# A change to a kernel

A Trainium2 kernel in Tile for eight cores. Each change is traced through the code before it is run; then its result is given, and at the end why.

## The inputs

From the reference program:

~~~python
kernel_name = 'mk_adaln_d1_jaxref_r4_eddf33'
~~~

The reference program's inputs, by name, type and shape, before any split over the cores:

~~~text
L0_attn_x: bfloat16 [16, 1024, 256]
L0_attn_q_w: bfloat16 [256, 256]
L0_attn_q_b: bfloat16 [256]
L0_attn_k_w: bfloat16 [256, 256]
L0_attn_k_b: bfloat16 [256]
L0_attn_v_w: bfloat16 [256, 256]
L0_attn_v_b: bfloat16 [256]
L0_attn_o_w: bfloat16 [256, 256]
L0_attn_o_b: bfloat16 [256]
L0_ffn_w_gate: bfloat16 [704, 256]
L0_ffn_w_up: bfloat16 [704, 256]
L0_ffn_w_down: bfloat16 [256, 704]
L0_c: bfloat16 [16, 256]
L0_wmod: bfloat16 [256, 1536]
~~~

## The kernel

This version passes the check below.

~~~python
import numpy as np
import concourse.bass as bass
import concourse.tile as tile
from concourse import mybir
from contextlib import ExitStack
F32 = mybir.dt.float32
BF = mybir.dt.bfloat16
F16 = mybir.dt.float16
I32 = mybir.dt.int32
I16 = mybir.dt.int16
ACT = mybir.ActivationFunctionType
OP = mybir.AluOpType
X = mybir.AxisListType.X
D, H, HD, S, I = 256, 16, 16, 1024, 704
CR = 63
def input_shard_spec():
    ax = ("core_a", "core_b", "hbm")
    return {
        "L0_attn_x": (ax, None, None),
        "L0_c": (ax, None),
        "L0_ffn_w_gate": (ax, None),
        "L0_ffn_w_up": (ax, None),
        "L0_ffn_w_down": (ax, None),
    }
def _consts(nc):
    slopes = np.array([(2.0 ** -0.5) * (2.0 ** -0.5) ** i for i in range(H)], np.float32)
    pos = np.arange(S, dtype=np.float32)
    ali = slopes[:, None] * pos[None, :]
    hi = ali.astype(np.float16)
    lo = (ali - hi.astype(np.float32)).astype(np.float16)
    kaug = np.zeros((2, 2, 16, 8, 512), np.float16)
    qaug = np.zeros((2, 16, 8, 512), np.float16)
    for h in range(H):
        for c in range(2):
            kaug[c, h % 2, 0, h // 2] = hi[h, 512 * c:512 * c + 512]
            kaug[c, h % 2, 1, h // 2] = lo[h, 512 * c:512 * c + 512]
            kaug[c, h % 2, 15, h // 2] = 1.0
        qaug[h % 2, 0, h // 2] = 1.0
        qaug[h % 2, 1, h // 2] = 1.0
    p = np.arange(64)[:, None]
    f = np.arange(128)[None, :]
    B = -60000.0
    msk = np.stack([np.where(f > p, B, 0.0), np.where(f > p + 64, B, 0.0),
                    np.where(p > f, B, 0.0), np.where(p + 64 > f, B, 0.0)], 1)
    msk = np.concatenate([msk, msk], 0).astype(np.float16)
    i64 = np.concatenate([np.eye(64), np.eye(64)], 0).astype(np.float16)
    c = {}
    c["kaug"] = nc.inline_tensor(kaug, name="c_kaug")
    c["qaug"] = nc.inline_tensor(qaug, name="c_qaug")
    c["msk"] = nc.inline_tensor(msk, name="c_msk")
    c["i64"] = nc.inline_tensor(i64, name="c_i64")
    c["id32"] = nc.inline_tensor(np.eye(128, dtype=np.float32), name="c_id32")
    c["id16"] = nc.inline_tensor(np.eye(128, dtype=np.float16), name="c_id16")
    c["nid16"] = nc.inline_tensor((-np.eye(128)).astype(np.float16), name="c_nid16")
    return c
def kernel(tc, ins, outs):
    nc = tc.nc
    V, G, A, PE, SP = nc.vector, nc.gpsimd, nc.scalar, nc.tensor, nc.sync
    consts = _consts(nc)
    x_in, c_in = ins["L0_attn_x"], ins["L0_c"]
    out = outs[0]
    with ExitStack() as es:
        cp = es.enter_context(tc.sbuf_pool(name="const", bufs=1))
        bp = es.enter_context(tc.sbuf_pool(name="batch", bufs=2))
        wp = es.enter_context(tc.sbuf_pool(name="work", bufs=2))
        pp = es.enter_context(tc.sbuf_pool(name="pexp", bufs=6))
        stp = es.enter_context(tc.psum_pool(name="st", bufs=3))
        op = es.enter_context(tc.psum_pool(name="acc", bufs=1))
        xp = es.enter_context(tc.psum_pool(name="mxp", bufs=1))
        mp = es.enter_context(tc.psum_pool(name="misc", bufs=2))
        def ps(shape, dt=F32):
            return mp.tile(shape, dt, name="mps", tag="mps")
        cs = cp.tile([2, D], BF, name="cs")
        SP.dma_start(cs[:], c_in[:, :])
        xs = []
        for b in range(2):
            xt = cp.tile([128, 8, D], BF, name=f"xt{b}")
            xs.append(xt)
        def load_x(b, q):
            SP.dma_start(xs[b][:, 4 * q:4 * q + 4, :], x_in[b, 512 * q:512 * q + 512, :].rearrange("(t p) f -> p t f", p=128))
        load_x(0, 0)
        wm = cp.tile([128, 2, 6 * D], BF, name="wm")
        A.dma_start(wm[:], ins["L0_wmod"].rearrange("(k p) f -> p k f", p=128))
        id32 = cp.tile([128, 128], F32, name="id32")
        id16 = cp.tile([128, 128], F16, name="id16")
        nid16 = cp.tile([128, 128], F16, name="nid16")
        msk = cp.tile([128, 4, 128], F16, name="msk")
        i64 = cp.tile([128, 64], F16, name="i64")
        A.dma_start(id32[:], consts["id32"][:, :])
        SP.dma_start(id16[:], consts["id16"][:, :])
        wns = {}
        for nm in ("k", "q", "v", "o"):
            wn = wp.tile([128, 2, D], BF, name="wn", bufs=2)
            (A if nm in "qk" else SP).dma_start(wn[:], ins[f"L0_attn_{nm}_w"].rearrange("(k p) f -> p k f", p=128))
            wns[nm] = wn
        bcol = cp.tile([128, 3, 2], BF, name="bcol")
        for i, nm in enumerate(("q", "k", "v")):
            SP.dma_start(bcol[:, i, :], ins[f"L0_attn_{nm}_b"].rearrange("(k p) -> p k", p=128))
        SP.dma_start(nid16[:], consts["nid16"][:, :])
        SP.dma_start(msk[:], consts["msk"][:, :, :])
        SP.dma_start(i64[:], consts["i64"][:, :])
        idb = cp.tile([128, 128], BF, name="idb")
        V.tensor_copy(idb[:], id16[:])
        zero = cp.tile([128, 136], F16, name="zero")
        V.memset(zero[:], 0.0)
        QA, KA, VA = {}, {}, {}
        def alloc_attn(b, c):
            qa = bp.tile([128, 8, 512], F16, name="QA", bufs=2)
            ka = bp.tile([128, 8, 512], F16, name="KA", bufs=3)
            va = bp.tile([128, 4, H, HD + 1], F16, name="VA", bufs=4)
            for j in range(2):
                SP.dma_start(qa[64 * j + 48:64 * j + 64, :, :], consts["qaug"][j, :, :, :])
                SP.dma_start(ka[64 * j + 48:64 * j + 64, :, :], consts["kaug"][c, j, :, :, :])
            G.memset(va[:, :, :, HD:HD + 1], 1.0)
            QA[b, c], KA[b, c], VA[b, c] = qa, ka, va
        ct = cp.tile([2, D], F32, name="ct")
        A.activation(ct[:], cs[:], ACT.Tanh, scale=0.5)
        V.scalar_tensor_tensor(ct[:], ct[:], 1.0, cs[:], op0=OP.add, op1=OP.mult)
        c2 = ct
        V.tensor_scalar(c2[:], ct[:], 128.0, None, op0=OP.mult)
        sT = cp.tile([128, 2, 2], F32, name="sT")
        p0 = ps([128, 2, 2])
        for k in range(2):
            PE.transpose(p0[:, k, :], c2[:, 128 * k:128 * k + 128], id32[0:2, 0:2])
        V.tensor_copy(sT[:], p0[:])
        sH = cp.tile([128, 2, 2], F16, name="sH")
        sL = cp.tile([128, 2, 2], F16, name="sL")
        V.tensor_copy(sH[:], sT[:])
        V.tensor_sub(sL[:], sT[:], sH[:])
        modT = cp.tile([128, 4, 2], F32, name="modT")
        for m in range(4):
            p0 = ps([128, 2])
            n = 0
            for k in range(2):
                for s_ in (sH, sL):
                    PE.matmul(p0[:], lhsT=wm[:, k, 128 * m:128 * m + 128], rhs=s_[:, k, :], start=n == 0, stop=n == 3)
                    n += 1
            V.tensor_scalar(modT[:, m, :], p0[:], 1.0 / 256, 1.0 if m >= 2 else 0.0, op0=OP.mult, op1=OP.add)
        ones = cp.tile([128, 128], F16, name="ones")
        V.memset(ones[:], 1.0)
        wT = {}
        def load_wT(nm):
            t = cp.tile([128, 2, D], BF, name=f"w{nm}T")
            p0 = ps([128, 2, D], BF)
            for k in range(2):
                for m in range(2):
                    PE.transpose(p0[:, k, 128 * m:128 * m + 128], wns[nm][:, m, 128 * k:128 * k + 128], idb[:])
            if nm == "q":
                A.activation(t[:], p0[:], ACT.Copy, scale=0.25)
            else:
                A.activation(t[:], p0[:], ACT.Copy)
            wT[nm] = t
        for nm in ("k", "q", "v"):
            load_wT(nm)
        bc32 = cp.tile([128, 3, 2], F32, name="bc32")
        V.tensor_copy(bc32[:], bcol[:])
        V.tensor_scalar(bc32[:, 0, :], bcol[:, 0, :], 0.25, None, op0=OP.mult)
        def ln_acc(mv, tiles, a, e):
            for i in range(a, e):
                st6 = wp.tile([128, 6], F32, name="st6", bufs=4)
                V.bn_stats(st6[:], tiles[i])
                V.bn_aggr(mv[:, i, :], st6[:])
        def ln_fin(mv, nt):
            v = wp.tile([128, 4], F32, name="lnv")
            y = wp.tile([128, 4], F32, name="lny")
            a = wp.tile([128, 4], F32, name="lna")
            nb = wp.tile([128, 4], F32, name="lnb")
            V.tensor_scalar(v[:, :nt], mv[:, :nt, 1], 1e-5, None, op0=OP.add)
            V.tensor_scalar(y[:, :nt].bitcast(I32), v[:, :nt].bitcast(I32), 1, None, op0=OP.logical_shift_right)
            V.tensor_scalar(y[:, :nt].bitcast(I32), y[:, :nt].bitcast(I32), -1.0, float(0x5F3759DF), op0=OP.mult, op1=OP.add)
            for _ in range(3):
                V.tensor_tensor(a[:, :nt], y[:, :nt], y[:, :nt], op=OP.mult)
                V.scalar_tensor_tensor(a[:, :nt], a[:, :nt], -0.5, v[:, :nt], op0=OP.mult, op1=OP.mult)
                V.scalar_tensor_tensor(y[:, :nt], a[:, :nt], 1.5, y[:, :nt], op0=OP.add, op1=OP.mult)
            V.scalar_tensor_tensor(nb[:, :nt], mv[:, :nt, 0], -1.0, y[:, :nt], op0=OP.mult, op1=OP.mult)
            return y, nb
        qk_ready = set()
        used = [0, 0]
        def acq(k=0):
            while used[k] >= 2:
                yield
            used[k] += 1
        def rel(k=0):
            used[k] -= 1
        def qkv(b, hf):
            sc = nc.dram_tensor(f"sc{b}{hf}", [2, 2, 256, 512], F16)
            tl = [xs[b][:, 4 * hf + t, :] for t in range(4)]
            mv = wp.tile([128, 4, 2], F32, name="mv", bufs=4)
            ln_acc(mv, tl, 0, 2)
            yield
            ln_acc(mv, tl, 2, 4)
            yield
            r, nb = ln_fin(mv, 4)
            hH = bp.tile([128, 2, 512], F16, name="hH")
            hL = bp.tile([128, 2, 512], F16, name="hL", bufs=1)
            nh = [wp.tile([128, 2, D], F32, name="hx", bufs=4) for _ in range(2)]
            for t in range(4):
                G.tensor_scalar(nh[t // 2][:, t % 2, :], tl[t], r[:, t:t + 1], nb[:, t:t + 1], op0=OP.mult, op1=OP.add)
            yield
            yield
            for k in range(2):
                yield from acq()
                p0 = ps([128, 512])
                for t in range(4):
                    PE.transpose(p0[:, 128 * t:128 * t + 128], nh[t // 2][:, t % 2, 128 * k:128 * k + 128], id32[:])
                yield
                h32 = wp.tile([128, 512], F32, name="h32")
                A.activation(hH[:, k, :], p0[:], ACT.Identity, bias=modT[:, k, b:b + 1], scale=modT[:, 2 + k, b:b + 1])
                A.activation(h32[:], p0[:], ACT.Identity, bias=modT[:, k, b:b + 1], scale=modT[:, 2 + k, b:b + 1])
                rel()
                G.tensor_sub(hL[:, k, :], h32[:], hH[:, k, :])
                yield
            alloc_attn(b, hf)
            for nm, dst, i in (("k", KA[b, hf], 1), ("q", QA[b, hf], 0)):
                for m in range(2):
                    hi = wp.tile([128, 512], F16, name="hi", bufs=3)
                    lo = wp.tile([128, 512], F16, name="lo", bufs=3)
                    yield from acq()
                    p0 = ps([128, 512])
                    nn = 0
                    for s_ in (hH, hL):
                        for k in range(2):
                            PE.matmul(p0[:], lhsT=wT[nm][:, k, 128 * m:128 * m + 128], rhs=s_[:, k, :], start=nn == 0, stop=nn == 3)
                            nn += 1
                    yield
                    bias = bc32[:, i, m:m + 1]
                    A.activation(hi[:], p0[:], ACT.Identity, bias=bias)
                    if (b, hf) == (0, 0):
                        V.scalar_tensor_tensor(lo[:], p0[:], bias, hi[:], op0=OP.add, op1=OP.subtract)
                    else:
                        f32 = wp.tile([128, 512], F32, name="h32")
                        A.activation(f32[:], p0[:], ACT.Identity, bias=bias)
                        G.tensor_sub(lo[:], f32[:], hi[:])
                    rel()
                    SP.dma_start(sc[i, 0, 128 * m:128 * m + 128, :], hi[:])
                    SP.dma_start(sc[i, 1, 128 * m:128 * m + 128, :], lo[:])
                    yield
                for s_, w in enumerate((0, 1, 0) if nm == "k" else (0, 0, 1)):
                    for j in range(2):
                        (A if (b, hf) == (0, 0) and j else SP).dma_start(dst[64 * j + 16 * s_:64 * j + 16 * s_ + 16, :, :],
                                     sc[i, w, :, :].rearrange("(g j d) c -> j d g c", j=2, d=16)[j])
            for t2 in range(2):
                yield from acq()
                p0 = ps([128, 2, D])
                for t in range(2):
                    for k in range(2):
                        o = 128 * (2 * t2 + t)
                        PE.matmul(p0[:, t, :], lhsT=hH[:, k, o:o + 128], rhs=wT["v"][:, k, :], start=k == 0, stop=k == 1)
                yield
                A.activation(VA[b, hf][:, 2 * t2:2 * t2 + 2, :, 0:HD], p0[:].rearrange("p t (h d) -> p t h d", d=HD), ACT.Copy)
                rel()
                yield
            qk_ready.add((b, hf))
        def max_ops(b, c, g):
            qa = QA[b, c]
            W = c + 1
            mx = wp.tile([128, 2, 4, W], F32, name=f"mx{c}", bufs=4)
            out_ = []
            def op(t, cc):
                nk = 512 if cc < c else 128 * (t + 1)
                last = cc == c
                px = xp.tile([128, 2, 512], F32, name="xps")
                for j in range(2):
                    o = 64 * j
                    PE.matmul(px[:, j, :nk], lhsT=qa[o:o + CR, g, 128 * t:128 * t + 128], rhs=KA[b, cc][o:o + CR, g, 0:nk],
                              start=True, stop=not last, tile_position=(o, 0), skip_group_check=True)
                if last:
                    for u in range(2):
                        for j in range(2):
                            o = 64 * j
                            PE.matmul(px[:, j, nk - 128 + 64 * u:nk - 64 + 64 * u], lhsT=msk[o:o + 64, 2 + u, :], rhs=i64[o:o + 64, :],
                                      start=False, stop=u == 1, tile_position=(o, 0), skip_group_check=True)
                V.tensor_reduce(mx[:, :, t, cc], px[:, :, :nk], axis=X, op=OP.max)
            def fin0():
                m16 = wp.tile([128, 8], F16, name="m16")
                if W == 1:
                    V.tensor_copy(m16[:], mx[:].rearrange("p j t w -> p (j t w)"))
                else:
                    V.tensor_tensor(m16[:].rearrange("p (j t) -> p j t", j=2), mx[:, :, :, 0], mx[:, :, :, 1], op=OP.max)
                return m16
            def fin1(m16):
                pT = ps([8, 128])
                PE.matmul(pT[:], lhsT=m16[:], rhs=nid16[:], start=True, stop=True)
                return pT
            def fin2(pT):
                mT = wp.tile([8, 128], F16, name="mT")
                V.tensor_copy(mT[:], pT[:])
                for j in range(2):
                    SP.dma_start(qa[64 * j + CR:64 * j + CR + 1, g, :], mT[4 * j:4 * j + 4, :])
            return [(op, t, cc) for t in range(4) for cc in range(W)], fin0, fin1, fin2
        def stage_max(b, c, gg):
            qa = QA[b, c]
            W = c + 1
            mx = wp.tile([128, 2, 2, 4, W], F32, name=f"mx{c}")
            for g2 in range(2):
                g = 2 * gg + g2
                for t in range(4):
                    for cc in range(W):
                        nk = 512 if cc < c else 128 * (t + 1)
                        for j in range(2):
                            o = 64 * j
                            p0 = xp.tile([128, 512], F32, name="xps")
                            last = cc == c
                            PE.matmul(p0[:, :nk], lhsT=qa[o:o + CR, g, 128 * t:128 * t + 128], rhs=KA[b, cc][o:o + CR, g, 0:nk],
                                      start=True, stop=not last, tile_position=(o, 0), skip_group_check=True)
                            if last:
                                for u in range(2):
                                    PE.matmul(p0[:, nk - 128 + 64 * u:nk - 64 + 64 * u], lhsT=msk[o:o + 64, 2 + u, :], rhs=i64[o:o + 64, :],
                                              start=False, stop=u == 1, tile_position=(o, 0), skip_group_check=True)
                            V.tensor_reduce(mx[:, j, g2, t, cc:cc + 1], p0[:, :nk], axis=X, op=OP.max)
            m16 = wp.tile([128, 16], F16, name="m16")
            if c == 0:
                V.tensor_copy(m16[:], mx[:].rearrange("p j g t w -> p (j g t w)"))
            else:
                V.tensor_tensor(m16[:].rearrange("p (j g t) -> p j g t", j=2, g=2), mx[:, :, :, :, 0], mx[:, :, :, :, 1], op=OP.max)
            pT = ps([16, 128])
            PE.matmul(pT[:], lhsT=m16[:], rhs=nid16[:], start=True, stop=True)
            mT = wp.tile([16, 128], F16, name="mT")
            V.tensor_copy(mT[:], pT[:])
            for j in range(2):
                SP.dma_start(qa[64 * j + CR:64 * j + CR + 1, 2 * gg:2 * gg + 2, :], mT[8 * j:8 * j + 8, :])
        Os, Ps, Abs = {}, {}, {}
        def qk_exp(b, c, g, kt):
            qa = QA[b, c]
            q0 = max(0, 128 * kt - 512 * c)
            n = 512 - q0
            ka = KA[b, kt // 4]
            kc = 128 * (kt % 4)
            sts = [stp.tile([128, 512], F32, name="sps") for j in range(2)]
            for j in range(2):
                o = 64 * j
                PE.matmul(sts[j][:, :n], lhsT=ka[o:o + 64, g, kc:kc + 128], rhs=qa[o:o + 64, g, q0:512],
                          start=True, stop=kt < 4 * c, tile_position=(o, 0), skip_group_check=True)
            if kt >= 4 * c:
                for u in range(2):
                    for j in range(2):
                        o = 64 * j
                        PE.matmul(sts[j][:, 64 * u:64 * u + 64], lhsT=msk[o:o + 64, u, :], rhs=i64[o:o + 64, :], start=False,
                                  stop=u == 1, tile_position=(o, 0), skip_group_check=True)
            pj = []
            for j in range(2):
                P = pp.tile([128, 512], BF, name="P")
                A.activation(P[:, :n], sts[j][:, :n], ACT.Exp)
                pj.append(P)
            Ps[b, c, g, kt] = pj
        def pv(b, c, g, kt):
            q0 = max(0, 128 * kt - 512 * c)
            if kt == 0:
                O = op.tile([128, 4, 2, HD + 1], F32, name="O")
                Os[b, c, g] = O
                PE.matmul(O[:].rearrange("p a b c -> p (a b c)"), lhsT=zero[:, 0:128], rhs=zero[:, 0:136], start=True, stop=False, skip_group_check=True)
            O = Os[b, c, g]
            pj = Ps.pop((b, c, g, kt))
            for j in range(2):
                for qt in range(q0 // 128, 4):
                    off = 128 * qt - q0
                    PE.matmul(O[:, qt, j, :], lhsT=pj[j][:, off:off + 128], rhs=VA[b, kt // 4][:, kt % 4, 2 * g + j, :],
                              start=False, stop=kt == 4 * c + qt, skip_group_check=True)
            if kt == 4 * c + 3:
                Ab = Abs[b, c]
                R = wp.tile([128, 4, 2], F32, name="R")
                V.reciprocal(R[:], O[:, :, :, HD])
                V.tensor_tensor(Ab[:, :, 32 * g:32 * g + 32].rearrange("p t (j d) -> p t j d", j=2), O[:, :, :, 0:HD],
                                R[:].unsqueeze(3).broadcast_to([128, 4, 2, HD]), op=OP.mult)
        C22 = float(2 ** 22)
        def quant32(src, dst, P, nb):
            mx = wp.tile([128, 32], F32, name="qmx", bufs=4)
            rs = wp.tile([128, 32], F32, name="qrs", bufs=4)
            V.tensor_reduce(mx[:P, :nb], src, axis=X, op=OP.max, apply_absolute_value=True)
            yield
            V.tensor_scalar(mx[:P, :nb], mx[:P, :nb], (1.0 + 2.0 ** -22) / 6.0, 1e-12, op0=OP.mult, op1=OP.max)
            yield
            V.reciprocal(rs[:P, :nb], mx[:P, :nb])
            y = wp.tile([128, 32, 16], F32, name="qy", bufs=4)
            m = wp.tile([128, 32, 16], F32, name="qm", bufs=4)
            q = y
            G.tensor_tensor(y[:P, :nb], src, rs[:P, :nb].unsqueeze(2).broadcast_to([P, nb, 16]), op=OP.mult)
            yield
            yield
            V.tensor_scalar(m[:P, :nb].bitcast(I32), y[:P, :nb].bitcast(I32), 0x7F800000, None, op0=OP.bitwise_and)
            yield
            V.tensor_scalar(m[:P, :nb], m[:P, :nb], 1.0, 1.5 * C22, op0=OP.max, op1=OP.mult)
            G.tensor_tensor(y[:P, :nb], y[:P, :nb], m[:P, :nb], op=OP.add)
            G.tensor_tensor(q[:P, :nb], y[:P, :nb], m[:P, :nb], op=OP.subtract)
            G.tensor_tensor(dst, q[:P, :nb], mx[:P, :nb].unsqueeze(2).broadcast_to([P, nb, 16]), op=OP.mult)
            yield
            yield
            yield
        def quant16(src, dst, nb):
            mx = wp.tile([128, 44], F32, name="hmx", bufs=4)
            rs = wp.tile([128, 44], F32, name="hrs", bufs=4)
            V.tensor_reduce(mx[:, :nb], src, axis=X, op=OP.max, apply_absolute_value=True)
            yield
            V.tensor_scalar(mx[:, :nb], mx[:, :nb], 1.0 / 6.0, 1e-12, op0=OP.mult, op1=OP.max)
            yield
            V.reciprocal(rs[:, :nb], mx[:, :nb])
            y = wp.tile([128, 44, 16], F16, name="hy", bufs=4)
            m = wp.tile([128, 44, 16], F16, name="hm", bufs=4)
            G.tensor_tensor(y[:, :nb], src, rs[:, :nb].unsqueeze(2).broadcast_to([128, nb, 16]), op=OP.mult)
            yield
            yield
            V.tensor_scalar(m[:, :nb].bitcast(I16), y[:, :nb].bitcast(I16), 0x7C00, None, op0=OP.bitwise_and)
            yield
            V.tensor_scalar(m[:, :nb], m[:, :nb], 1.0, 768.0, op0=OP.max, op1=OP.mult)
            yield
            V.tensor_tensor(y[:, :nb], y[:, :nb], m[:, :nb], op=OP.add)
            yield
            V.tensor_tensor(y[:, :nb], y[:, :nb], m[:, :nb], op=OP.subtract)
            G.tensor_tensor(dst, y[:, :nb], mx[:, :nb].unsqueeze(2).broadcast_to([128, nb, 16]), op=OP.mult)
            yield
            yield
        NW = 2 * 88 * 2 + 6 * 32
        wall = cp.tile([128, 8, NW], F16, name="wall")
        def ffn_weights():
            wmine = cp.tile([128, NW], F16, name="wmine")
            G.memset(wmine[:], 0.0)
            for i, nm in enumerate(("gate", "up")):
                wn = wp.tile([88, D], BF, name="fwn")
                SP.dma_start(wn[:], ins[f"L0_ffn_w_{nm}"][:, :])
                wq = wp.tile([88, D], F16, name="fwq")
                yield from quant32(wn[:].rearrange("p (a e) -> p a e", e=16), wq[:].rearrange("p (a e) -> p a e", e=16), 88, 16)
                yield from acq()
                p0 = ps([128, 2, 88], F16)
                for k in range(2):
                    PE.transpose(p0[:, k, :], wq[:, 128 * k:128 * k + 128], id16[:88, :88])
                yield
                V.tensor_copy(wmine[:, 176 * i:176 * i + 176], p0[:].rearrange("p k n -> p (k n)"))
                rel()
                yield
            wn = wp.tile([32, I], BF, name="fwn2", bufs=1)
            SP.dma_start(wn[:], ins["L0_ffn_w_down"][:, :])
            wq = wp.tile([32, I], F16, name="fwq2", bufs=1)
            for u in range(2):
                sl = slice(352 * u, 352 * u + 352)
                yield from quant32(wn[:, sl].rearrange("p (a e) -> p a e", e=16), wq[:, sl].rearrange("p (a e) -> p a e", e=16), 32, 22)
            yield from acq()
            p0 = ps([128, 6, 32], F16)
            for k in range(6):
                P = 128 if k < 5 else 64
                PE.transpose(p0[:P, k, :], wq[:, 128 * k:128 * k + P], id16[:32, :32])
            yield
            V.tensor_copy(wmine[:, 352:352 + 160], p0[:, 0:5, :].rearrange("p k n -> p (k n)"))
            V.tensor_copy(wmine[:64, 512:544], p0[:64, 5, :])
            rel()
            yield
            stack = ExitStack()
            cc = stack.enter_context(tc.collective(replica_groups=[list(range(8))], shared_outs=[wall[:]], sems=1))
            (recv,) = cc.sems
            yield
            cc.remote_dma_broadcast_einops(wall[:], wmine[:], remote_sem=recv, repeat="R p f -> S p R f")
            for _ in range(12):
                yield
            cc.wait_inc(recv, 16, acquire=[wall[:]])
            stack.close()
            wall_ok[0] = True
            yield
        wall_ok = [False]
        def w_gu(i, k, q):
            return wall[:, 2 * q:2 * q + 2, 176 * i + 88 * k:176 * i + 88 * k + 88]
        rowmod, woG, boG = {}, [], []
        def rowmods():
            sHB = wp.tile([128, 2, 2, 128], F16, name="xq", bufs=4)
            sLB = wp.tile([128, 2, 2, 128], F16, name="xq", bufs=4)
            sH32 = cp.tile([128, 2, 2], F32, name="sH32")
            sL32 = cp.tile([128, 2, 2], F32, name="sL32")
            G.tensor_copy(sH32[:], sH[:])
            G.tensor_copy(sL32[:], sL[:])
            for k in range(2):
                for b in range(2):
                    G.tensor_scalar(sHB[:, k, b, :], ones[:], sH32[:, k, b:b + 1], None, op0=OP.mult)
                    G.tensor_scalar(sLB[:, k, b, :], ones[:], sL32[:, k, b:b + 1], None, op0=OP.mult)
            for b in range(2):
                for sec, nm in ((2, "ga"), (3, "sb"), (4, "cb"), (5, "gb")):
                    yield from acq()
                    p0 = ps([128, D])
                    n = 0
                    for k in range(2):
                        for s_ in (sHB, sLB):
                            PE.matmul(p0[:], lhsT=s_[:, k, b, :], rhs=wm[:, k, D * sec:D * sec + D], start=n == 0, stop=n == 3)
                            n += 1
                    yield
                    t = cp.tile([128, D], F32, name=f"{nm}{b}")
                    if nm == "sb":
                        A.activation(t[:], p0[:], ACT.Copy, scale=1.0 / 256)
                    elif nm == "cb":
                        A.activation(t[:], p0[:], ACT.Copy, scale=1.0 / 256, bias=1.0)
                    else:
                        sg = wp.tile([128, D], F32, name="y0", bufs=3)
                        mg = wp.tile([128, D], F32, name="y0", bufs=3)
                        A.activation(t[:], p0[:], ACT.Copy, scale=1.0 / 256)
                        V.tensor_scalar(sg[:], t[:], 0.0, 2.0, op0=OP.is_ge, op1=OP.mult)
                        V.scalar_tensor_tensor(mg[:], t[:], -1.0, t[:], op0=OP.mult, op1=OP.max)
                        V.tensor_scalar(mg[:], mg[:], 0.25, None, op0=OP.max)
                        V.scalar_tensor_tensor(t[:], sg[:], -1.0, mg[:], op0=OP.add, op1=OP.mult)
                    rowmod[nm, b] = t
                    rel()
                    yield
            yield from acq()
            load_wT("o")
            rel()
            obr = cp.tile([1, D], BF, name="obr")
            SP.dma_start(obr[:], ins["L0_attn_o_b"][:].unsqueeze(0))
            one1 = cp.tile([1, 128], BF, name="one1")
            V.memset(one1[:], 1.0)
            bvB = cp.tile([128, 2, 128], BF, name="bvB")
            for k in range(2):
                G.tensor_scalar(bvB[:, k, :], ones[:], bc32[:, 2, k:k + 1], None, op0=OP.mult)
            yield from acq()
            pbo = ps([128, D])
            PE.matmul(pbo[:], lhsT=one1[:], rhs=obr[:], start=True, stop=False)
            for k in range(2):
                PE.matmul(pbo[:], lhsT=bvB[:, k, :], rhs=wT["o"][:, k, :], start=False, stop=k == 1)
            for b in range(2):
                t = wp.tile([128, D], F32, name="y0", bufs=3)
                V.tensor_tensor(t[:], pbo[:], rowmod["ga", b][:], op=OP.mult)
                bh = cp.tile([1, D], F16, name=f"boH{b}")
                bl = cp.tile([1, D], F16, name=f"boL{b}")
                V.tensor_copy(bh[:], t[0:1, :])
                V.tensor_sub(bl[:], t[0:1, :], bh[:])
                hl = cp.tile([2, D], F16, name=f"boG{b}")
                SP.dma_start(hl[0:1, :], bh[:])
                SP.dma_start(hl[1:2, :], bl[:])
                boG.append(hl)
            rel()
            yield
            for b in range(2):
                hi = cp.tile([128, 2, D], F16, name=f"woH{b}")
                lo = cp.tile([128, 2, D], F16, name=f"woL{b}")
                for k in range(2):
                    w32 = wp.tile([128, D], F32, name="y0", bufs=3)
                    G.tensor_tensor(w32[:], wT["o"][:, k, :], rowmod["ga", b][:], op=OP.mult)
                    V.tensor_copy(hi[:, k, :], w32[:])
                    G.tensor_sub(lo[:, k, :], w32[:], hi[:, k, :])
                woG.append((hi, lo))
                yield
        def bcn(t, n):
            return t[:].unsqueeze(1).broadcast_to([128, n, D])
        def ffn(b, c, t0, n, pa=None, bk=0):
            pa = pa or ps
            Ab = Abs[b, c]
            x1 = bp.tile([128, 2, D], F32, name="x1", bufs=4)
            yield from acq(bk)
            pT = pa([128, 2, 2, 128], F16)
            for t in range(n):
                for k in range(2):
                    PE.transpose(pT[:, t, k, :], Ab[:, t0 + t, 128 * k:128 * k + 128], id16[:])
            yield
            aT = bp.tile([128, 2, 2, 128], F16, name="aT", bufs=3)
            A.activation(aT[:, :n], pT[:, :n], ACT.Copy)
            rel(bk)
            yield
            yield from acq(bk)
            p0 = pa([128, 2, D])
            for t in range(n):
                PE.matmul(p0[:, t, :], lhsT=idb[:], rhs=xs[b][:, 4 * c + t0 + t, :], start=True, stop=False)
                PE.matmul(p0[:, t, :], lhsT=ones[0:2, :], rhs=boG[b][:], start=False, stop=False)
                i = 0
                for k in range(2):
                    for w in woG[b]:
                        PE.matmul(p0[:, t, :], lhsT=aT[:, t, k, :], rhs=w[:, k, :], start=False, stop=i == 3)
                        i += 1
            yield
            A.activation(x1[:, :n, :], p0[:, :n, :], ACT.Copy)
            rel(bk)
            yield
            mv = wp.tile([128, 4, 2], F32, name="mv", bufs=4)
            ln_acc(mv, [x1[:, t, :] for t in range(n)], 0, n)
            yield
            r, nb = ln_fin(mv, n)
            h2 = wp.tile([128, 2, D], F32, name="hx", bufs=4)
            for t in range(n):
                G.tensor_scalar(h2[:, t, :], x1[:, t, :], r[:, t:t + 1], nb[:, t:t + 1], op0=OP.mult, op1=OP.add)
            G.tensor_tensor(h2[:, :n], h2[:, :n], bcn(rowmod["cb", b], n), op=OP.mult)
            G.tensor_tensor(h2[:, :n], h2[:, :n], bcn(rowmod["sb", b], n), op=OP.add)
            yield
            yield
            yield
            xq = wp.tile([128, 2, D], F16, name="xq", bufs=4)
            yield from quant32(h2[:, :n].rearrange("p t (a e) -> p (t a) e", e=16), xq[:, :n].rearrange("p t (a e) -> p (t a) e", e=16), 128, 16 * n)
            yield from acq(bk)
            pT = pa([128, 2, 2, 128], F16)
            for t in range(n):
                for k in range(2):
                    PE.transpose(pT[:, t, k, :], xq[:, t, 128 * k:128 * k + 128], id16[:])
            yield
            xT = bp.tile([128, 2, 2, 128], F16, name="xT", bufs=4)
            A.activation(xT[:, :n], pT[:, :n], ACT.Copy)
            rel(bk)
            yield
            ym = bp.tile([128, 2, D], BF, name="ym", bufs=4)
            yms[b, c, t0] = ym
            hhs = {}
            def gu(t):
                hh = wp.tile([128, I], F16, name="hh", bufs=4)
                hhs[t] = hh
                for q in range(4):
                    yield from acq(bk)
                    pg = pa([128, 2, 176])
                    for i in range(2):
                        for k in range(2):
                            PE.matmul(pg[:, i, :].rearrange("p (r n) -> p r n", r=2), lhsT=xT[:, t, k, :], rhs=w_gu(i, k, q), start=k == 0, stop=k == 1)
                    yield
                    th = wp.tile([128, 176], F32, name="th")
                    A.activation(th[:], pg[:, 0, :], ACT.Tanh, scale=0.5)
                    V.scalar_tensor_tensor(th[:], th[:], 1.0, pg[:, 0, :], op0=OP.add, op1=OP.mult)
                    V.tensor_tensor(hh[:, 176 * q:176 * q + 176], th[:], pg[:, 1, :], op=OP.mult)
                    rel(bk)
                    yield
            def rest(t):
                hq = hhs[t]
                yield from quant16(hhs[t][:].rearrange("p (a e) -> p a e", e=16), hq[:].rearrange("p (a e) -> p a e", e=16), 44)
                yield from acq(bk)
                pT2 = pa([128, 6, 128], F16)
                for k in range(6):
                    P = 128 if k < 5 else 64
                    PE.transpose(pT2[:P, k, :], hq[:, 128 * k:128 * k + P], id16[:])
                yield
                hT = wp.tile([128, 6, 128], F16, name="hT", bufs=4)
                A.activation(hT[:, 0:5, :], pT2[:, 0:5, :], ACT.Copy)
                A.activation(hT[:64, 5, :], pT2[:64, 5, :], ACT.Copy)
                rel(bk)
                yield
                yield from acq(bk)
                p0 = pa([128, D])
                for k in range(6):
                    P = 128 if k < 5 else 64
                    PE.matmul(p0[:].rearrange("p (r n) -> p r n", r=8), lhsT=hT[:P, k, :], rhs=wall[:P, :, 352 + 32 * k:384 + 32 * k], start=k == 0, stop=k == 5)
                yield
                y0 = wp.tile([128, D], F32, name="y0", bufs=3)
                A.activation(y0[:], p0[:], ACT.Copy, scale=0.5)
                rel(bk)
                G.tensor_tensor(y0[:], y0[:], rowmod["gb", b][:], op=OP.mult)
                G.tensor_tensor(ym[:, t, :], y0[:], x1[:, t, :], op=OP.add)
            yield from gu(0)
            if n == 1:
                yield from rest(0)
            else:
                a, e = gu(1), rest(0)
                while a or e:
                    if a and next(a, 1):
                        a = None
                    if e and next(e, 1):
                        e = None
                    yield
                yield from rest(1)
            ready.append((b, c, t0, n))
        yms, ready = {}, []
        def gathers():
            while True:
                if not ready:
                    yield
                    continue
                b, c, t0, ns = ready.pop(0)
                ym = yms[b, c, t0]
                every = nc.dram_tensor(f"ev{b}{c}{t0}", [8, 128, ns * D], BF)
                stack = ExitStack()
                cc = stack.enter_context(tc.collective(replica_groups=[list(range(8))], shared_outs=[every[:, :, :]], sems=1))
                (recv,) = cc.sems
                yield
                cc.remote_dma_broadcast_einops(every[:, :, :], ym[:, :ns, :].rearrange("p t f -> p (t f)"), remote_sem=recv, repeat="R p f -> S R p f")
                for _ in range(10 if not tail[0] else 0):
                    yield
                cc.wait_inc(recv, 16, acquire=[every[:, :, :]])
                stack.close()
                r0 = 512 * c + 128 * t0
                for r in range(8):
                    SP.dma_start(out[2 * r + b, r0:r0 + 128 * ns, :].rearrange("(t p) f -> p t f", p=128), every[r, :, :].rearrange("p (t f) -> p t f", f=D))
                yield
        tail = [False]
        def run(*gens):
            for g_ in gens:
                yield from g_
        def waitfor(cond):
            while not cond():
                yield
        def lazy(f, *a):
            yield from f(*a)
        steps = [(b, c, g, kt) for b in range(2) for c in range(2) for g in range(8) for kt in range(4 * c + 4)]
        first = {}
        for i, (b, c, g, kt) in enumerate(steps):
            if kt == 0:
                first[b, c, g] = i
        LAT = 5
        load_x(0, 1)
        for _ in qkv(0, 0):
            pass
        load_x(1, 0)
        load_x(1, 1)
        done_chunks = set()
        att = lambda b, c: (lambda: (b, c) in done_chunks)
        maxq = []
        groups = [(b, c, g) for b in range(2) for c in range(2) for g in range(8)]
        gi = [0]
        pend1, pend2 = [], []
        def pull_group():
            b, c, g = groups[gi[0]]
            gi[0] += 1
            ops, fin0, fin1, fin2 = max_ops(b, c, g)
            ln, S0 = 4 * c + 4, first[b, c, g]
            for k, o in enumerate(ops):
                maxq.append([S0 - LAT - ln + (k + 1) * ln / len(ops), o, (fin0, fin1, fin2) if k == len(ops) - 1 else None])
        def max_fin():
            while pend2:
                f, pT = pend2.pop(0)
                f(pT)
                rel()
            if pend1 and used[0] < 2:
                f1, f2, m16 = pend1.pop(0)
                used[0] += 1
                pend2.append((f2, f1(m16)))
        def do_max(i):
            if not maxq:
                if gi[0] == len(groups) or groups[gi[0]][:2] not in qk_ready:
                    return False
                pull_group()
            if maxq[0][0] > i:
                return False
            _, (f, t, cc), fin = maxq.pop(0)
            f(t, cc)
            if fin:
                pend1.append((fin[1], fin[2], fin[0]()))
            return True
        pro = run(rowmods(), ffn_weights(), qkv(0, 1))
        k = 0
        while do_max(-1):
            max_fin()
            for _ in range(4):
                next(pro, None)
        for _ in range(4):
            max_fin()
        for _ in pro:
            pass
        streams = [
            run(waitfor(att(0, 0)), lazy(qkv, 1, 0), lazy(ffn, 0, 0, 0, 2), waitfor(att(0, 1)), lazy(qkv, 1, 1),
                lazy(ffn, 0, 1, 0, 2), waitfor(att(1, 0)), lazy(ffn, 1, 0, 0, 2)),
            run(waitfor(att(0, 0)), lazy(ffn, 0, 0, 2, 2), waitfor(att(0, 1)),
                lazy(ffn, 0, 1, 2, 2), waitfor(att(1, 0)), lazy(ffn, 1, 0, 2, 2)),
        ]
        gat = gathers()
        with tc.manual_schedule(engines={mybir.EngineType.PE, mybir.EngineType.Activation, mybir.EngineType.DVE, mybir.EngineType.Pool}):
            prev = None
            for i, st_ in enumerate(steps):
                b, c, g, kt = st_
                if g == 0 and kt == 0:
                    Abs[b, c] = bp.tile([128, 4, D], F16, name="Ab")
                sa, sb_ = streams if i % 2 else streams[::-1]
                qk_exp(*st_)
                next(sa, None)
                do_max(i)
                next(sb_, None)
                max_fin()
                if prev:
                    pv(*prev)
                    if prev[2:] == (7, 4 * prev[1] + 3):
                        done_chunks.add(prev[:2])
                prev = st_
                next(sa, None)
                do_max(i)
                next(sb_, None)
                next(gat)
            pv(*prev)
            done_chunks.add((1, 1))
            tail[0] = True
            live = streams + [ffn(1, 1, 0, 1), ffn(1, 1, 1, 1), ffn(1, 1, 2, 1), ffn(1, 1, 3, 1)]
            for k in range(600):
                live = [g_ for g_ in live if next(g_, 1) is None]
                next(gat)
                if not live and not ready:
                    break
            for k in range(3):
                next(gat)
~~~

## The check

Each version is built for the chip and then run in the instruction-level simulator with its race detector on. The run must end, and the outputs must be finite and agree with the reference within bounds. A version can fail by a data race, a semaphore race, a deadlock, NaN or inf, wrong values, a read of memory that it has not written, or a refusal by the build. The simulator fills memory that was never written with NaN and refuses most reads of bytes that still belong to an earlier tile. Tile gives a tile its slot at its first write; tiles of one tag take their slots in the order in which the code first writes them, while other ready work may be reordered; a deadlock over slots is found when the kernel is built.

## Change 1, to the kernel above

~~~diff
--- before.py
+++ after.py
@@ -53,9 +53,61 @@
     c["id16"] = nc.inline_tensor(np.eye(128, dtype=np.float16), name="c_id16")
     c["nid16"] = nc.inline_tensor((-np.eye(128)).astype(np.float16), name="c_nid16")
     return c
+class _Plan:
+    def __init__(self):
+        self.t = {"PE": 0.0, "ACT": 0.0, "DVE": 0.0, "POOL": 0.0}
+        self.ready = {}
+        self.cur = "main"
+    def add(self, eng, cost, lat):
+        t0 = max(self.t[eng], self.ready.get(self.cur, 0.0))
+        self.t[eng] = t0 + cost
+        self.ready[self.cur] = t0 + cost + lat
+def _n(ap):
+    n = 1
+    for d in ap.shape[1:]:
+        n *= d
+    return n
+class _Eng:
+    def __init__(self, eng, plan, key):
+        self._e, self._p, self._k = eng, plan, key
+    def __getattr__(self, name):
+        f = getattr(self._e, name)
+        if name in ("dma_start", "remote_dma_broadcast_einops"):
+            return f
+        p, k = self._p, self._k
+        def call(*a, **kw):
+            out = a[0]
+            n = _n(out)
+            if k == "PE":
+                n = _n(kw["rhs"]) if "rhs" in kw else _n(out)
+                half = kw.get("tile_position") is not None
+                p.add(k, max(0.03, n * 0.0005) * (0.5 if half else 1.0), 0.15)
+            elif k == "ACT":
+                p.add(k, n * 0.000833 + 0.08, 0.15)
+            elif k == "DVE":
+                if name == "tensor_reduce":
+                    c = _n(a[1]) * 0.00104 + 0.065
+                elif name == "reciprocal":
+                    c = n * 0.0083 + 0.06
+                elif n < 100:
+                    c = 0.07
+                elif name == "tensor_scalar":
+                    c = n * 0.0004 + 0.07
+                elif out.dtype == F16:
+                    c = n * 0.0007 + 0.06
+                else:
+                    c = n * 0.00104 + 0.07
+                p.add(k, c, 0.08)
+            else:
+                c = n * 0.0011 + 0.25 if name == "tensor_scalar" else n * 0.0021 + 0.1
+                p.add(k, c, 0.15)
+            return f(*a, **kw)
+        return call
 def kernel(tc, ins, outs):
     nc = tc.nc
-    V, G, A, PE, SP = nc.vector, nc.gpsimd, nc.scalar, nc.tensor, nc.sync
+    plan = _Plan()
+    V, G, A, PE = (_Eng(e, plan, k) for e, k in ((nc.vector, "DVE"), (nc.gpsimd, "POOL"), (nc.scalar, "ACT"), (nc.tensor, "PE")))
+    SP = nc.sync
     consts = _consts(nc)
     x_in, c_in = ins["L0_attn_x"], ins["L0_c"]
     out = outs[0]
@@ -176,8 +228,9 @@
             return y, nb
         qk_ready = set()
         used = [0, 0]
+        pend1, pend2 = [], []
         def acq(k=0):
-            while used[k] >= 2:
+            while used[k] >= 2 or (k == 0 and pend1 and used[k] >= 1):
                 yield
             used[k] += 1
         def rel(k=0):
@@ -272,7 +325,7 @@
                                       start=False, stop=u == 1, tile_position=(o, 0), skip_group_check=True)
                 V.tensor_reduce(mx[:, :, t, cc], px[:, :, :nk], axis=X, op=OP.max)
             def fin0():
-                m16 = wp.tile([128, 8], F16, name="m16")
+                m16 = wp.tile([128, 8], F16, name="m16", bufs=6)
                 if W == 1:
                     V.tensor_copy(m16[:], mx[:].rearrange("p j t w -> p (j t w)"))
                 else:
@@ -691,81 +744,123 @@
         maxq = []
         groups = [(b, c, g) for b in range(2) for c in range(2) for g in range(8)]
         gi = [0]
-        pend1, pend2 = [], []
         def pull_group():
             b, c, g = groups[gi[0]]
             gi[0] += 1
             ops, fin0, fin1, fin2 = max_ops(b, c, g)
             ln, S0 = 4 * c + 4, first[b, c, g]
             for k, o in enumerate(ops):
-                maxq.append([S0 - LAT - ln + (k + 1) * ln / len(ops), o, (fin0, fin1, fin2) if k == len(ops) - 1 else None])
-        def max_fin():
-            while pend2:
-                f, pT = pend2.pop(0)
+                maxq.append([S0 - LAT - ln + (k + 1) * ln / len(ops), o, (b, c, g, fin0, fin1, fin2) if k == len(ops) - 1 else None])
+        crow = {}
+        def max_fin(force=False):
+            if pend2 and (force or plan.ready["fin"] <= plan.t["PE"]):
+                plan.cur = "fin"
+                key, f, pT = pend2.pop(0)
                 f(pT)
                 rel()
-            if pend1 and used[0] < 2:
-                f1, f2, m16 = pend1.pop(0)
+                crow[key] = plan.ready["fin"] + 2.9
+                return True
+            if pend1 and not pend2 and used[0] < 2 and (force or pend1[0][3] <= plan.t["PE"]):
+                key, f1, f2, _, m16 = pend1.pop(0)
+                plan.cur = "fin"
+                plan.ready["fin"] = 0.0
                 used[0] += 1
-                pend2.append((f2, f1(m16)))
-        def do_max(i):
+                pend2.append((key, f2, f1(m16)))
+                return True
+            return False
+        def do_max(i, force=False):
             if not maxq:
                 if gi[0] == len(groups) or groups[gi[0]][:2] not in qk_ready:
                     return False
                 pull_group()
-            if maxq[0][0] > i:
+            if len(pend1) >= 3 or maxq[0][0] > i or not (force or plan.ready.get("mx", 0) <= plan.t["PE"]):
                 return False
+            plan.cur = "mx"
             _, (f, t, cc), fin = maxq.pop(0)
             f(t, cc)
             if fin:
-                pend1.append((fin[1], fin[2], fin[0]()))
+                m16 = fin[3]()
+                pend1.append((fin[:3], fin[4], fin[5], plan.ready["mx"], m16))
             return True
         pro = run(rowmods(), ffn_weights(), qkv(0, 1))
-        k = 0
-        while do_max(-1):
-            max_fin()
+        while do_max(-1, True):
+            while max_fin(True):
+                pass
             for _ in range(4):
                 next(pro, None)
-        for _ in range(4):
-            max_fin()
+        while max_fin(True):
+            pass
         for _ in pro:
             pass
-        streams = [
-            run(waitfor(att(0, 0)), lazy(qkv, 1, 0), lazy(ffn, 0, 0, 0, 2), waitfor(att(0, 1)), lazy(qkv, 1, 1),
-                lazy(ffn, 0, 1, 0, 2), waitfor(att(1, 0)), lazy(ffn, 1, 0, 0, 2)),
-            run(waitfor(att(0, 0)), lazy(ffn, 0, 0, 2, 2), waitfor(att(0, 1)),
-                lazy(ffn, 0, 1, 2, 2), waitfor(att(1, 0)), lazy(ffn, 1, 0, 2, 2)),
-        ]
-        gat = gathers()
+        t0_ = max(plan.t.values())
+        for k in plan.t:
+            plan.t[k] = t0_
+        streams = {
+            "Q": run(waitfor(att(0, 0)), lazy(qkv, 1, 0), waitfor(att(0, 1)), lazy(qkv, 1, 1)),
+            "A": run(waitfor(att(0, 0)), lazy(ffn, 0, 0, 0, 2), waitfor(att(0, 1)),
+                     lazy(ffn, 0, 1, 0, 2), waitfor(att(1, 0)), lazy(ffn, 1, 0, 0, 2)),
+            "B": run(waitfor(att(0, 0)), lazy(ffn, 0, 0, 2, 2), waitfor(att(0, 1)),
+                     lazy(ffn, 0, 1, 2, 2), waitfor(att(1, 0)), lazy(ffn, 1, 0, 2, 2)),
+            "G": gathers(),
+        }
+        def pump(names):
+            some = False
+            for nm in names:
+                if nm in streams and plan.ready.get(nm, 0) <= plan.t["PE"] + 0.05:
+                    plan.cur = nm
+                    before = dict(plan.t)
+                    if next(streams[nm], 1) is not None:
+                        del streams[nm]
+                    some |= before != plan.t
+            return some
         with tc.manual_schedule(engines={mybir.EngineType.PE, mybir.EngineType.Activation, mybir.EngineType.DVE, mybir.EngineType.Pool}):
             prev = None
+            order = ["A", "B"]
+            exps = [0.0] * 3
             for i, st_ in enumerate(steps):
                 b, c, g, kt = st_
                 if g == 0 and kt == 0:
                     Abs[b, c] = bp.tile([128, 4, D], F16, name="Ab")
-                sa, sb_ = streams if i % 2 else streams[::-1]
+                if kt == 0:
+                    while (b, c, g) not in crow:
+                        if not max_fin(True) and not do_max(i + 99, True):
+                            if not pump(["Q", "A", "B"]):
+                                plan.t["PE"] += 0.2
+                gate = max(exps[1], crow[b, c, g] if kt == 0 else 0.0)
+                while plan.t["PE"] < gate:
+                    order.reverse()
+                    if not (max_fin() or do_max(i + 6) or pump(["Q"] + order)):
+                        break
+                key = f"s{i}"
+                plan.cur = key
+                plan.ready[key] = gate
                 qk_exp(*st_)
-                next(sa, None)
-                do_max(i)
-                next(sb_, None)
-                max_fin()
+                exps = [exps[2], plan.t["ACT"] - 0.45, plan.t["ACT"]]
+                start = plan.t["PE"]
+                next(streams["G"])
+                while plan.t["PE"] < start + 0.9:
+                    order.reverse()
+                    if not (max_fin() | do_max(i + 4) | pump(["Q"] + order)):
+                        break
                 if prev:
+                    plan.cur = pkey
                     pv(*prev)
                     if prev[2:] == (7, 4 * prev[1] + 3):
                         done_chunks.add(prev[:2])
-                prev = st_
-                next(sa, None)
-                do_max(i)
-                next(sb_, None)
-                next(gat)
+                prev, pkey = st_, key
+            plan.cur = pkey
             pv(*prev)
             done_chunks.add((1, 1))
             tail[0] = True
-            live = streams + [ffn(1, 1, 0, 1), ffn(1, 1, 1, 1), ffn(1, 1, 2, 1), ffn(1, 1, 3, 1)]
-            for k in range(600):
-                live = [g_ for g_ in live if next(g_, 1) is None]
-                next(gat)
-                if not live and not ready:
-                    break
+            todo = [0, 1, 2, 3]
+            while len(streams) > 1 or ready or todo:
+                while todo and len(streams) < 5:
+                    t = todo.pop(0)
+                    streams[f"T{t}"] = ffn(1, 1, t, 1)
+                names = [n_ for n_ in streams if n_ != "G"]
+                if not pump(names):
+                    nxt = min([plan.ready.get(n_, 0) for n_ in names], default=0)
+                    plan.t["PE"] = max(plan.t["PE"], nxt)
+                next(streams["G"])
             for k in range(3):
-                next(gat)
+                next(streams["G"])
~~~

### Trace

1. Diff in order.
 - `_Plan`, `_n`, `_Eng`: a Python clock model around the four compute engines; no tile.
 - `V, G, A, PE` become wrappers; `SP` stays raw.
 - `pend1, pend2` move above `acq`; `acq` also yields when `pend1` is non-empty and a `mps` slot is used.
 - `m16` gets `bufs=6`.
 - `max_fin` and `do_max` gain `force`, model-time gates, keys and `crow`.
 - The prologue drains with `while max_fin(True)`.
 - `streams` becomes Q, A, B, G, with `pump`; `qkv(1,·)` leaves the first ffn stream.
 - Step loop: waits on `crow`, then on `gate`, then a 0.9 filling loop.
 - Tail: at most four ffn streams besides G.

2. Does the wrapper break a call? `call` uses `out = a[0]`, and each compute call passes its output first. `n = _n(kw["rhs"]) if "rhs" in kw else _n(out)` covers both matmul and `PE.transpose`. Each `tensor_reduce` passes its source as `a[1]`. `dma_start` returns the raw method, so `A.dma_start` works. `__getattr__` is only reached for missing names, and `_e`, `_p`, `_k` are set. Arguments go on unchanged by `return f(*a, **kw)`; no operand, dtype or memory changes.

3. Tuple shapes. `maxq` ends in `(b, c, g, fin0, fin1, fin2)`; `pend1.append((fin[:3], fin[4], fin[5], plan.ready["mx"], m16))` with `m16 = fin[3]()`. `max_fin` unpacks `key, f1, f2, _, m16` and pushes `(key, f2, f1(m16))`. These agree. `plan.ready["fin"]` is read only with `pend2` non-empty, after `plan.ready["fin"] = 0.0`.

4. Prologue. `do_max(-1, True)`: group 0 thresholds are -8..-5, group 1 -4..-1, group 2 starts at 0; eight operations run. Could `pro` spin in `acq` for ever with `pend1` left? `pro` is one sequential generator holding at most one `mps` slot, so `used[0] < 2` holds at every `max_fin(True)` and both lists drain. Then `for _ in pro` meets an empty `pend1`. Closed.

5. Does a score read the max row before it is written? `qk_exp` reads `qa[o:o+64, ...]`, row 63 included; `fin2` writes it by DMA. `crow[key]` is set only after `f(pT)`, and `while (b, c, g) not in crow` precedes the first score of each group. The DMA is therefore traced before the read, and Tile adds the wait. The max matmuls read only `o:o + CR`, 63 rows.

6. Can that loop spin? Suppose step 96 needs (1,0,0) and Q is unfinished: `max_fin` and `do_max` return False, `pump` runs Q, A and B, and if nothing is added `plan.t["PE"] += 0.2` brings each stream past its ready time. If both `mps` slots are held, their holders reach `rel()` without a nested `acq` of the same generator: in `gu` and `rest` every `acq` is followed by `rel` before the next. With `used` at 1 and `pend1` waiting, `max_fin(True)` takes the other slot. No spin.

7. Per-engine order is fixed under `manual_schedule`, so a slot deadlock needs a tile whose slot is freed only by later instructions on a blocked path. `mps`, 2 slots: the pending `pT` is counted in `used[0]`, so at most two are live. `xps`, 1 slot: each write is followed by its `tensor_reduce` within one call. `O`, 1 slot: `pv` runs in order and the group's last call reads it. `P`, 6: previous and current step hold 4. `m16`: `len(pend1) >= 3` blocks further operations, so 6 slots suffice.

8. Three streams at once. `hx`, 4 slots: Q's `nh` is 2, `h2` in A and B one each, total 4. `mv`: 3 of 4. `lny` and `lnb`, 2 slots: no yield stands between `ln_fin` and the `G.tensor_scalar` readers. `hH` 2, `hL` 1: one qkv at a time. `xq`, `qy`, `qm`, `hy`, `hm`: one per ffn, of 4. `hh`: two per ffn of n=2, so A and B fill 4 exactly. `aT`: 2 of 3. `th`, `y0`, `h32`: consumed without a yield.

9. Long-lived tiles. `QA`, 2 slots: QA(1,0) takes the slot of QA(0,0), and Q waits `att(0, 0)`. `KA`, 3: KA(1,1) takes KA(0,0), whose last reader is chunk (0,1), and Q waits `att(0, 1)`. `VA`: four tiles, 4 slots. `Ab`, 2: Ab(1,0) is first written at the end of group (1,0,0), near step 100; the ffn(0,0) transposes that read Ab(0,0) are the first work of A and B after step 32. Ab(1,1) is first written near step 136; its predecessor's readers start once ffn(0,0) ends and chunk (0,1) is done. An n=2 ffn is roughly 53 resumptions, and each step normally offers one or more, with 100 steps available. This has margin, though it is not a proof.

10. Tail. `while todo and len(streams) < 5` counts G, so at most four ffns run. `x1`, `xT`, `hT`: 4 each, enough. `aT` has 3: run it with T0..T3. T0 and T1 take `mps`; T0's aT is copied, T2 takes a slot, then aT1, T3's transposes, aT2, and at the model times 0.66 and 0.72 aT3 is traced before T0's matmuls. Is that a cycle? aT3 on ScalarE waits for the reader of aT0. T0's matmuls come next on PE after T3's transposes; their `mps` slot is that of pT2, freed by the copy aT2, which precedes aT3. They run, free aT0, and aT3 follows. No cycle.

11. Could `hh` overflow in the tail? If A and B still held two each when T0 reached `gu`, a fifth `hh` could block VectorE ahead of the quant16 whose result is read by the transposes that free one. T0 must first pass transposes, layer norm, three Pool waits and quant32, over twenty resumptions. Chunk (1,0) ends at step 128 and the tail starts at 192; ffn(1,0) no longer queues behind `qkv(1, 1)`. In chunk (1,1) the modelled max reduction costs about 7.4 per eight steps, so steps are not shorter than about 1 and A and B get time in the gaps. Overflow looks improbable; the exact schedule is not computed here.

12. Gathers. G is resumed once per step and once per tail round; `ym` has 4 slots, and in the tail a gather takes about three resumptions while an ffn takes dozens. After `ready` empties, three further `next(streams["G"])` issue the last broadcast, the `wait_inc` and the output DMAs. All cores trace the same order, since the clock is a function of shapes only.

13. Values and banks. No arithmetic operand changed. The PSUM pools still total 3 + 1 + 2 + 2 = 8 banks, and the Trainium skill's PSUM page gives 8. Two live tiles never share one; the growth of `m16` is four tiny slots.

14. Weighing: no certain fault. The riskiest new element is slot pressure from three interleaved streams, closed by the count of 4 for `hx` and by `len(streams) < 5` in the tail; the residual doubt is `hh` and `Ab` if the modelled pacing lags. The forecast is a pass.

Verdict before the run: it passes the check (chance of passing: 82 in 100).

### Result

The version passed the check.

## Why change 1 passed

A near version deadlocked:

~~~text
concourse.bass_interp.DeadlockException: Deadlock detected!
Tile x1_7197 (needed by I-7276, InstActivation from kernel.py::104) is waiting for a slot of tag 'x1' (without tag= or offset=, a tile's tag is its name) of pool 'batch' (bufs=4); all of that tag's slots are held by x1_5898, x1_6014, x1_7189, x1_7193.
Tile mps_7281 (needed by I-7282, InstMatmult from kernel.py::104) is waiting for a slot of tag 'mps' (without tag= or offset=, a tile's tag is its name) of pool 'misc' (bufs=2); all of that tag's slots are held by mps_7228, mps_7243.
If the tiles on a line above must be live at the same time, raise bufs= for their tag or give some of them another tag.
[cut]
~~~

From that version to this one:

~~~diff
--- before.py
+++ after.py
@@ -853,7 +853,9 @@
             done_chunks.add((1, 1))
             tail[0] = True
-            for t in range(4):
-                streams[f"T{t}"] = ffn(1, 1, t, 1)
-            while len(streams) > 1 or ready:
+            todo = [0, 1, 2, 3]
+            while len(streams) > 1 or ready or todo:
+                while todo and len(streams) < 5:
+                    t = todo.pop(0)
+                    streams[f"T{t}"] = ffn(1, 1, t, 1)
                 names = [n_ for n_ in streams if n_ != "G"]
                 if not pump(names):
~~~

The easiest place to break was the tail, where the ffn streams of the last chunk join A and B. Each `ffn` takes one `x1` tile from `bufs=4` and needs it until the last add, `G.tensor_tensor(ym[:, t, :], y0[:], x1[:, t, :], op=OP.add)`. The line `while todo and len(streams) < 5` keeps this right: G counts as a stream, so at most four ffns are live and four `x1` slots suffice.

The near version started all four tail ffns at once: with A and B still live, that is six for four slots. Its message shows four `x1` holders and x1_7197 waiting. Likely x1_5898 and x1_6014 belong to A and B, and x1_7189 and x1_7193 to the first two tail streams. Under `manual_schedule` the order on each engine is fixed, so ScalarE stops at I-7276. One of mps_7228 and mps_7243 is likely the `p0` that I-7276 itself reads, and the read that would free the other likely stands behind it, so I-7282 cannot get its `mps` slot either, and the work that would free an `x1` is never reached.

The deciding rule comes from the code (one `x1` per ffn, four slots) and the message.

On a chip. No chip run of this version is shown, and a pass in the simulator leaves that open.

The trace in hindsight. The forecast was right. Step 10 decided it: it counted G in the limit and set `x1` at 4 slots for four ffns.

Step 11 is false at "over twenty resumptions": an ffn has 18 printed yields before `gu`, so `gu` is entered on the 19th resumption when no `acq` waits. Step 12 is false at "about three resumptions": with `tail[0]` set, a gather takes two.

Step 10 is false at "aT3 is traced before T0's matmuls": its times 0.66 and 0.72 leave out that `add` starts a stream's second transpose only after the first one's latency of 0.15. Counted that way from zeroed clocks, T0 is ready at about 0.87 and T3 at about 1.26, so T0's matmuls are traced first; the conclusion that there is no cycle stands. In step 12 the clock is not a function of shapes only, since `call` also looks at op names, dtypes and `tile_position`; these are the same on every core, so the order is still common.

Steps 9 and 11 rested on estimated pacing. The pass settles their open doubts about `hh` and `Ab` for this schedule.

To carry over. When a change to a fixed-order Tile kernel lets more generators run together, multiply the long-lived tiles of each by the largest number live at once, older streams included, and compare that with `bufs`.
